# A change to a kernel

A Trainium2 kernel in Tile for eight cores. Each change is traced through the code before it is run; then its result is given, and at the end why.

## The inputs

From the reference program:

~~~python
kernel_name = 'mk_sandwich_d1_jaxref_r4_703b8e'
~~~

The reference program's inputs, by name, type and shape, before any split over the cores:

~~~text
L0_attn_u: bfloat16 [8, 2048, 256]
L0_attn_A_log: bfloat16 [64]
L0_attn_D: bfloat16 [256]
L0_attn_C_re: bfloat16 [256, 64]
L0_attn_C_im: bfloat16 [256, 64]
L0_attn_log_dt: bfloat16 [256]
L0_ffn_Wg: bfloat16 [8, 256]
L0_ffn_bg: bfloat16 [8]
L0_ffn_w1: bfloat16 [8, 512, 256]
L0_ffn_w2: bfloat16 [8, 256, 256]
~~~

## The kernel

This version passes the check below.

~~~python
import numpy as np
import concourse.bass as bass
import concourse.tile as tile
from concourse import mybir
F32 = mybir.dt.float32
F16 = mybir.dt.float16
BF16 = mybir.dt.bfloat16
ALU = mybir.AluOpType
ACTF = mybir.ActivationFunctionType
AX = mybir.AxisListType
PSUM = bass.MemoryType.PSUM
DRAM = bass.MemoryType.DRAM
GROUPS = [list(range(8))]
P = 128
NCH = 16
MC = 32
NS = 64
EPS = 1e-5
def input_shard_spec():
    ax = ("core_a", "core_b", "hbm")
    return {
        "L0_attn_u": (ax, None, None),
        "L0_attn_D": (ax,),
        "L0_attn_C_re": (ax, None),
        "L0_attn_log_dt": (ax,),
        "L0_ffn_w1": (ax, None, None),
        "L0_ffn_w2": (ax, None, None),
    }
def kernel(tc, ins, outs):
    nc = tc.nc
    out = outs[0]
    u = ins["L0_attn_u"]
    V, S, G, T = nc.vector, nc.scalar, nc.gpsimd, nc.tensor
    from contextlib import ExitStack
    with ExitStack() as es:
        cp = es.enter_context(tc.tile_pool(name="const", bufs=1))
        big = es.enter_context(tc.tile_pool(name="big", bufs=1))
        sm = es.enter_context(tc.tile_pool(name="small", bufs=3))
        wk = es.enter_context(tc.tile_pool(name="work", bufs=3))
        cvs = ExitStack()
        cv = cvs.enter_context(tc.tile_pool(name="conv", bufs=1))
        CW = 128 + 255 + 129 + 1 + 128 + 256
        cst = np.zeros((P, CW), np.float16)
        cst[:, 0:128] = np.eye(P)
        cst[np.arange(P), 128 + 127 - np.arange(P)] = 1.0
        cst[:, 383:512] = np.arange(129)[None, :]
        cst[:, 512] = -(127.0 - np.arange(P))
        cst[0, 513] = 1.0
        cst[0, 641 : 641 + 64] = 1.0
        cst[0, 641 + 128 + 64 : 641 + 256] = 1.0
        cst_t = nc.inline_tensor(cst, name="c_all")
        c16 = cp.tile([P, CW], F16, name="c16")
        xt = big.tile([P, NCH, 256], BF16, name="xt")
        prow = cp.tile([1, 128], BF16, name="prow")
        cd = cp.tile([MC, 2, NS], BF16, name="cd")
        S.dma_start(out=prow[:, 0:64], in_=ins["L0_attn_A_log"][:].rearrange("(o m) -> o m", o=1))
        S.dma_start(out=prow[:, 64:96], in_=ins["L0_attn_log_dt"][:].rearrange("(o m) -> o m", o=1))
        nc.sync.dma_start(out=xt[:, 0:4, :], in_=u[0, 0:512, :].rearrange("(c p) d -> p c d", p=P))
        G.dma_start(out=c16[:], in_=cst_t[:, :])
        S.dma_start(
            out=cd[:], in_=ins["L0_attn_C_re"][:, :].unsqueeze(1).to_broadcast([MC, 2, NS])
        )
        S.dma_start(out=prow[:, 96:128], in_=ins["L0_attn_D"][:].rearrange("(o m) -> o m", o=1))
        for g in range(1, 4):
            nc.sync.dma_start(
                out=xt[:, 4 * g : 4 * g + 4, :],
                in_=u[0, 512 * g : 512 * (g + 1), :].rearrange("(c p) d -> p c d", p=P),
            )
        w1n = cp.tile([P, 4, 256], BF16, name="w1n")
        nc.sync.dma_start(out=w1n[:], in_=ins["L0_ffn_w1"][0].rearrange("(b p) d -> p b d", p=P))
        w2n = cp.tile([P, 2, 256], BF16, name="w2n")
        nc.sync.dma_start(out=w2n[:], in_=ins["L0_ffn_w2"][0].rearrange("(b p) k -> p b k", p=P))
        wgn = cp.tile([8, 256], BF16, name="wgn")
        nc.sync.dma_start(out=wgn[:], in_=ins["L0_ffn_Wg"][:, :])
        bgb = cp.tile([P, 8], BF16, name="bgb")
        nc.sync.dma_start(out=bgb[:], in_=ins["L0_ffn_bg"][:].partition_broadcast(P))
        S.preload_act_table_set("natural_log_exp_and_others")
        idh = c16[:, 0:128]
        jbig = c16[:, 128:383]
        iota = c16[:, 383:512]
        row0 = c16[0:1, 513:641]
        half = [c16[0:1, 641:769], c16[0:1, 769:897]]
        eps_t = cp.tile([P, 1], F32, name="eps_t")
        V.memset(eps_t[:], EPS)
        ones = cp.tile([1, P], BF16, name="ones")
        V.memset(ones[:], 1.0)
        E1 = cv.tile([P, 16, 2, P], F16, name="E1")
        Gz = cv.tile([P, 16, 2, P], F16, name="Gz")
        AQ = cv.tile([P, 16, 8, 16], F32, name="AQ")
        aq = cv.tile([P, 16], F32, name="aq")
        um = cv.tile([P, 8, 17, MC], F16, name="um")
        T0 = cv.tile([P, MC, P], F16, name="T0")
        cnz = cv.tile([P, 16, 2], F16, name="cnz")
        V.memset(um[:, :, 0, :], 0.0)
        V.memset(E1[:, :, 0, 64:128], 0.0)
        V.memset(E1[:, :, 1, 0:64], 0.0)
        V.memset(Gz[64:128, :, 0, :], 0.0)
        V.memset(Gz[0:64, :, 1, :], 0.0)
        V.memset(AQ[:, :, :, 0:1], 0.0)
        V.memset(cnz[:], 0.0)
        def ln_consts(stats, n, want_nmr=True):
            sme = sm.tile([P, n], F32, name="sme")
            V.tensor_tensor(sme[:], stats[:, :, 1], stats[:, :, 4], op=ALU.add)
            dme = sm.tile([P, n], F32, name="dme")
            V.tensor_tensor(dme[:], stats[:, :, 1], stats[:, :, 4], op=ALU.subtract)
            vs = sm.tile([P, n], F32, name="vs")
            V.tensor_tensor(vs[:], stats[:, :, 2], stats[:, :, 5], op=ALU.add)
            d2 = sm.tile([P, n], F32, name="d2")
            V.scalar_tensor_tensor(d2[:], dme[:], 0.25, dme[:], op0=ALU.mult, op1=ALU.mult)
            var = sm.tile([P, n], F32, name="var")
            V.scalar_tensor_tensor(var[:], vs[:], 1.0 / 256, d2[:], op0=ALU.mult, op1=ALU.add)
            return sme, var
        def rstd_act(var, n):
            lv = sm.tile([P, n], F32, name="lv")
            S.activation(lv[:], var[:], ACTF.Ln, bias=eps_t[:])
            rs = sm.tile([P, n], F32, name="rs")
            S.activation(rs[:], lv[:], ACTF.Exp, scale=-0.5)
            return rs
        MAGIC = float(0x5F3759DF)
        def rstd_dve(var, n):
            v = sm.tile([P, n], F32, name="nv")
            V.tensor_scalar(v[:], var[:], EPS, None, op0=ALU.add)
            y = sm.tile([P, n], F32, name="ny")
            V.tensor_scalar(
                y[:].bitcast(mybir.dt.int32), v[:].bitcast(mybir.dt.int32), -0.5, MAGIC, op0=ALU.mult, op1=ALU.add
            )
            for _ in range(3):
                a = sm.tile([P, n], F32, name="na")
                V.scalar_tensor_tensor(a[:], y[:], -0.5, y[:], op0=ALU.mult, op1=ALU.mult)
                b = sm.tile([P, n], F32, name="nb")
                V.tensor_tensor(b[:], a[:], v[:], op=ALU.mult)
                y2 = sm.tile([P, n], F32, name="ny")
                V.scalar_tensor_tensor(y2[:], b[:], 1.5, y[:], op0=ALU.add, op1=ALU.mult)
                y = y2
            return y
        def neg_mean_rstd(sme, rs, n):
            nm = sm.tile([P, n], F32, name="nm")
            V.scalar_tensor_tensor(nm[:], sme[:], -0.5, rs[:], op0=ALU.mult, op1=ALU.mult)
            return nm
        ENG = mybir.EngineType
        ms = tc.manual_schedule(engines={ENG.PE, ENG.Activation, ENG.DVE})
        ms.__enter__()
        kp = cvs.enter_context(tc.tile_pool(name="kprep", bufs=1))
        kps_ = ExitStack()
        kpp = kps_.enter_context(tc.tile_pool(name="kps", bufs=1, space=PSUM))
        tpp = kps_.enter_context(tc.tile_pool(name="tpp", bufs=3, space=PSUM))
        pp = kpp.tile([P, 160], F32, name="pp")
        T.matmul(pp[:, 0:96], ones[:], prow[:, 0:96], start=True, stop=True)
        T.matmul(pp[0:64, 96:97], prow[:, 0:64], ones[:, 0:1], start=True, stop=True)
        T.matmul(pp[64:128, 96:97], prow[:, 0:64], ones[:, 0:1], start=True, stop=True)
        for h in range(2):
            T.matmul(
                pp[:, 97:113], half[h], prow[:, 64:96].rearrange("p (q h) -> p h q", h=2)[:, h, :],
                start=(h == 0), stop=(h == 1),
            )
        ep = kp.tile([P, 113], F32, name="ep")
        S.activation(ep[:], pp[:, 0:113], ACTF.Exp)
        lamb, dtb, lamc, dtp = ep[:, 0:64], ep[:, 64:96], ep[:, 96:97], ep[:, 97:113]
        neg = kp.tile([P, 1], F32, name="neg")
        G.tensor_copy(neg[:], c16[:, 512:513])
        idb = cp.tile([P, P], BF16, name="idb")
        G.tensor_copy(idb[:], idh)
        cwp = kpp.tile([P, MC + 16], BF16, name="cwp")
        ctp = cwp[:, 0:MC]
        T.transpose(ctp, cd[:].rearrange("m h n -> m (h n)"), idb[0:MC, 0:MC])
        nld = kp.tile([P, 16], F32, name="nld")
        Z = kp.tile([P, 16, 129], F32, name="Z")
        W = kp.tile([P, 16, 2, NS], F32, name="W")
        xs = cv.tile([P, 8, NCH, MC], F16, name="xs")
        wall = big.tile([P, 8, 1536], BF16, name="wall")
        wsrc = big.tile([P, 1536], BF16, name="wsrc")
        wps = kpp.tile([P, 12, P], BF16, name="wps")
        EX = kp.tile([P, 16, 129], F16, name="EX")
        kth = kp.tile([P, MC], F16, name="kth")
        wgT = cp.tile([P, 2, 8], F16, name="wgT")
        wgp = cwp[:, MC:].rearrange("p (h e) -> p h e", h=2)
        rs_, nm_, sv = {}, {}, {}
        def ln1_stats(g):
            st = sm.tile([P, 4, 6], F32, name="st1")
            for k in range(4):
                V.bn_stats(st[:, k, :], xt[:, 4 * g + k, :])
            sv[g] = ln_consts(st, 4)
        def ln1_rstd(g):
            rs_[g] = rstd_act(sv[g][1], 4)
        def ln1_nm(g):
            nm_[g] = neg_mean_rstd(sv[g][0], rs_[g], 4)
        def ln1_norm(g, k, eng):
            c = 4 * g + k
            dst = xs[:, :, c, :]
            src = xt[:, c, :].rearrange("p (s m) -> p s m", s=8)
            if eng == 0:
                V.tensor_scalar(dst, src, rs_[g][:, k : k + 1], nm_[g][:, k : k + 1], op0=ALU.mult, op1=ALU.add)
            else:
                S.activation(dst, src, ACTF.Identity, scale=rs_[g][:, k : k + 1], bias=nm_[g][:, k : k + 1])
        ln1_stats(0)
        ln1_rstd(0)
        V.tensor_scalar(nld[:], dtp, lamc, -1.0, op0=ALU.mult, op1=ALU.mult)
        G.tensor_tensor(
            Z[:],
            nld[:].unsqueeze(2).to_broadcast([P, 16, 129]),
            iota.unsqueeze(1).to_broadcast([P, 16, 129]),
            op=ALU.mult,
        )
        S.activation(aq[:], nld[:], ACTF.Exp, scale=128.0)
        ctv = ctp.rearrange("p (q h) -> p q h", h=2)
        V.tensor_copy(cnz[0:64, :, 0], ctv[0:64, :, 0])
        V.tensor_copy(cnz[64:128, :, 1], ctv[64:128, :, 1])
        ln1_stats(1)
        ln1_rstd(1)
        ln1_nm(0)
        ln1_norm(0, 0, 0)
        ln1_norm(0, 1, 0)
        ln1_norm(0, 2, 1)
        ln1_norm(0, 3, 1)
        G.tensor_tensor(
            W[:].rearrange("p q h n -> p (q h) n"),
            dtb.unsqueeze(2).to_broadcast([P, MC, NS]),
            lamb.unsqueeze(1).to_broadcast([P, MC, NS]),
            op=ALU.mult,
        )
        for h in range(2):
            for b in range(4):
                T.transpose(wps[:, 4 * h + b, :], w1n[:, b, 128 * h : 128 * h + 128], idb[:])
        for kb in range(2):
            for b in range(2):
                T.transpose(wps[:, 8 + 2 * kb + b, :], w2n[:, b, 128 * kb : 128 * kb + 128], idb[:])
        for h in range(2):
            T.transpose(wgp[:, h, :], wgn[:, 128 * h : 128 * h + 128], idb[0:8, 0:8])
        ln1_stats(2)
        ln1_rstd(2)
        ln1_nm(1)
        ln1_norm(1, 0, 0)
        ln1_norm(1, 1, 0)
        ln1_norm(1, 2, 1)
        ln1_norm(1, 3, 1)
        S.activation(EX[:, 0:8, :], Z[:, 0:8, :], ACTF.Exp)
        ln1_stats(3)
        ln1_rstd(3)
        ln1_nm(2)
        ln1_norm(2, 0, 0)
        ln1_norm(2, 1, 0)
        ln1_norm(2, 2, 0)
        ln1_norm(2, 3, 1)
        S.activation(EX[:, 8:16, :], Z[:, 8:16, :], ACTF.Exp)
        ln1_nm(3)
        ln1_norm(3, 0, 0)
        ln1_norm(3, 1, 0)
        ln1_norm(3, 2, 0)
        ln1_norm(3, 3, 1)
        kps = pp[:, 128:160]
        T.matmul(kps, row0, prow[:, 96:128], start=True, stop=False)
        for q in range(16):
            T.matmul(kps[:, 2 * q : 2 * q + 2], EX[:, q, 0:128], cnz[:, q, :], start=False, stop=(q == 15))
        V.tensor_copy(kth[:], kps)
        V.tensor_copy(wgT[:], wgp)
        S.activation(wsrc[:], wps[:].rearrange("p a b -> p (a b)"), ACTF.Copy)
        S.activation(E1[:, :, 0, 0:64], W[:, :, 0, :], ACTF.Exp, scale=neg[:])
        S.activation(E1[:, :, 1, 64:128], W[:, :, 1, :], ACTF.Exp, scale=neg[:])
        with tc.collective(replica_groups=GROUPS, shared_outs=[um[:], wall[:]], sems=2) as cx:
            i1 = cx.remote_dma_broadcast_einops(
                um[:, :, 1:17, :], xs[:], remote_sem=cx.sems[0], rearrange="R p S c m -> S p R c m"
            )
            i2 = cx.remote_dma_broadcast_einops(
                wall[:], wsrc[:], remote_sem=cx.sems[1], repeat="R p f -> S p R f"
            )
            cx.wait_inc(cx.sems[0], i1, acquire=[um[:]])
            cx.wait_inc(cx.sems[1], i2, acquire=[wall[:]])
        for q in range(16):
            G.tensor_copy(AQ[:, q, :, 1:16], aq[:, q : q + 1].unsqueeze(2).to_broadcast([P, 8, 15]))
        G.tensor_tensor(
            Gz[64:128, :, 1, :], EX[64:128, :, 1:129], cnz[64:128, :, 1:2].to_broadcast([64, 16, P]), op=ALU.mult
        )
        for ib in range(8):
            tps0 = tpp.tile([P, 16, MC], F32, name="tps0")
            for ii in range(16):
                i = 16 * ib + ii
                T.matmul(tps0[:, ii, :], jbig[:, 127 - i : 255 - i], kth[:], start=True, stop=True)
            dst = T0[:, :, 16 * ib : 16 * ib + 16].rearrange("p m i -> p i m")
            if ib % 2 == 0:
                V.tensor_copy(dst, tps0[:])
            else:
                S.activation(dst, tps0[:], ACTF.Copy)
            if ib == 4:
                V.tensor_tensor(
                    Gz[0:64, :, 0, :], EX[0:64, :, 1:129], cnz[0:64, :, 0:1].to_broadcast([64, 16, P]), op=ALU.mult
                )
        kps_.close()
        ys = cv.tile([P, 2, 8, 8, MC], F16, name="ys")
        yr = big.tile([P, 2, 8, 8, MC], F16, name="yr")
        with tc.tile_pool(name="vps", bufs=2, space=PSUM) as vpp, tc.tile_pool(name="yps", bufs=5, space=PSUM) as ypp:
            vt, yt, xt_ = {}, {}, {}
            def conv_v(g):
                vt[g] = vpp.tile([P, 4, P], F32, name="vp")
                for k in range(4):
                    q = 4 * g + k
                    for h in range(2):
                        T.matmul(
                            vt[g][:, k, :], E1[:, q, h, :], um[:, :, 0:16, 2 * q + h], start=(h == 0), stop=(h == 1)
                        )
            def conv_scan(g):
                sx = xt_[g] = wk.tile([P, 4, P], F16, name="sx")
                V.tensor_tensor_scan(
                    sx[:].rearrange("p k t -> p (k t)"),
                    AQ[:, 4 * g : 4 * g + 4].rearrange("p k b c -> p (k b c)"),
                    vt[g][:].rearrange("p k t -> p (k t)"),
                    0.0,
                    op0=ALU.mult,
                    op1=ALU.add,
                )
            def conv_y(g):
                for j in range(2):
                    yp = ypp.tile([P, 4, P], F32, name="yp")
                    for kk in range(4):
                        q, h = 4 * g + 2 * j + kk // 2, kk % 2
                        T.matmul(yp[:, kk, :], T0[:, 2 * q + h, :], um[:, :, 1:17, 2 * q + h], start=True, stop=False)
                        T.matmul(yp[:, kk, :], Gz[:, q, h, :], xt_[g][:, q - 4 * g, :], start=False, stop=True)
                    m0 = 8 * g + 4 * j
                    for cf in range(2):
                        dst = ys[:, cf, :, :, m0 : m0 + 4].rearrange("p b c m -> p m b c")
                        ysrc = yp[:].rearrange("p m (b f c) -> p m b f c", b=8, f=2)[:, :, :, cf, :]
                        if j == 0 or g < 2 or cf == 0:
                            S.activation(dst, ysrc, ACTF.Copy)
                        else:
                            V.tensor_copy(dst, ysrc)
            conv_v(0)
            conv_scan(0)
            conv_v(1)
            conv_scan(1)
            conv_y(0)
            conv_v(2)
            conv_scan(2)
            conv_y(1)
            conv_v(3)
            conv_scan(3)
            conv_y(2)
            conv_y(3)
            with tc.collective(replica_groups=GROUPS, shared_outs=[yr[:]], sems=2) as cx:
                inc = [
                    cx.remote_dma_broadcast_einops(
                        yr[:, pc], ys[:, pc], remote_sem=cx.sems[pc], rearrange="R p S c m -> S p R c m"
                    )
                    for pc in range(2)
                ]
                for pc in range(2):
                    cx.wait_inc(cx.sems[pc], inc[pc], acquire=[yr[:, pc]])
        cvs.close()
        late = es.enter_context(tc.tile_pool(name="late", bufs=1))
        t1 = late.tile([P, NCH, 256], F32, name="t1")
        xT = late.tile([P, 2, 2048], F16, name="xT")
        mine = late.tile([P, NCH, 256], BF16, name="mine")
        cres = cp.tile([P, NCH], F32, name="cres")
        ce = cp.tile([P, NCH, 8], F32, name="ce")
        mh = cp.tile([P, 16], F32, name="mh")
        G.memset(mh[:], -0.5)
        rk = cp.tile([P, 8], F32, name="rk")
        V.tensor_scalar(rk[:], iota[:, 0:8], -1.0, 8.0, op0=ALU.mult, op1=ALU.add)
        evp = es.enter_context(tc.tile_pool(name="evp", bufs=2))
        hps = es.enter_context(tc.tile_pool(name="hps", bufs=2, space=PSUM))
        ops_ = es.enter_context(tc.tile_pool(name="ops", bufs=2, space=PSUM))
        tps = es.enter_context(tc.tile_pool(name="tps", bufs=1, space=PSUM))
        def stats_(src, n):
            st = sm.tile([P, n, 6], F32, name="st%d" % n)
            for k in range(n):
                V.bn_stats(st[:, k, :], src(k))
                yield
            dme = sm.tile([P, n], F32, name="dme%d" % n)
            V.tensor_tensor(dme[:], st[:, :, 1], st[:, :, 4], op=ALU.subtract)
            vs = sm.tile([P, n], F32, name="vs%d" % n)
            V.scalar_tensor_tensor(vs[:], st[:, :, 2], 256.0 * EPS, st[:, :, 5], op0=ALU.add, op1=ALU.add)
            sme = sm.tile([P, n], F32, name="sme%d" % n)
            V.tensor_tensor(sme[:], st[:, :, 1], st[:, :, 4], op=ALU.add)
            yield
            d2 = sm.tile([P, n], F32, name="d2%d" % n)
            V.scalar_tensor_tensor(d2[:], dme[:], 0.25, dme[:], op0=ALU.mult, op1=ALU.mult)
            yield
            var = sm.tile([P, n], F32, name="var%d" % n)
            V.scalar_tensor_tensor(var[:], vs[:], 1.0 / 256, d2[:], op0=ALU.mult, op1=ALU.add)
            rs = sm.tile([P, n], F32, name="rs%d" % n)
            G.tensor_tensor(rs[:], var[:], mh[:, 0:n], op=ALU.pow)
            yield
            yield
            return sme, rs
        def stage(c0, n, fast):
            fh = c0 // 8
            sme, rs = yield from stats_(lambda k: yr[:, fh, :, (c0 + k) % 8, :], n)
            for k in range(n):
                c = c0 + k
                V.scalar_tensor_tensor(
                    t1[:, c, :].rearrange("p (r m) -> p r m", r=8),
                    yr[:, fh, :, c % 8, :],
                    rs[:, k : k + 1],
                    xt[:, c, :].rearrange("p (r m) -> p r m", r=8),
                    op0=ALU.mult,
                    op1=ALU.add,
                )
                yield
            V.scalar_tensor_tensor(cres[:, c0 : c0 + n], sme[:], -0.5, rs[:], op0=ALU.mult, op1=ALU.mult)
            sme, rs = yield from stats_(lambda k: t1[:, c0 + k, :], n)
            nm = neg_mean_rstd(sme, rs, n)
            yield
            xn = wk.tile([P, 4, 256], F16, name="xn")
            for k in range(n):
                if fast and k % 2:
                    V.tensor_scalar(
                        xn[:, k, :], t1[:, c0 + k, :], rs[:, k : k + 1], nm[:, k : k + 1], op0=ALU.mult, op1=ALU.add
                    )
                else:
                    S.activation(
                        xn[:, k, :], t1[:, c0 + k, :], ACTF.Identity, scale=rs[:, k : k + 1], bias=nm[:, k : k + 1]
                    )
                yield
            tp = tps.tile([P, 2, 512], F16, name="tp")
            for k in range(n):
                for h in range(2):
                    T.transpose(tp[:, h, 128 * k : 128 * k + 128], xn[:, k, 128 * h : 128 * h + 128], idh)
            yield
            for h in range(2):
                dst = xT[:, h, 128 * c0 : 128 * (c0 + n)]
                if fast and h:
                    V.tensor_copy(dst, tp[:, h, 0 : 128 * n])
                else:
                    S.activation(dst, tp[:, h, 0 : 128 * n], ACTF.Copy)
                yield
            lg = tps.tile([P, 4, 8], F32, name="lg")
            for k in range(n):
                for h in range(2):
                    T.matmul(
                        lg[:, k, :], xT[:, h, 128 * (c0 + k) : 128 * (c0 + k) + 128], wgT[:, h, :],
                        start=(h == 0), stop=(h == 1),
                    )
            yield
            sh = [P, n, 8]
            l1 = sm.tile(sh, F32, name="l1")
            V.tensor_tensor(l1[:], lg[:, 0:n, :], bgb[:].unsqueeze(1).to_broadcast(sh), op=ALU.add)
            yield
            sel, mx = [], []
            for r in range(2):
                m = sm.tile([P, n], F32, name="m%d" % r)
                V.tensor_reduce(m[:], l1[:], axis=AX.X, op=ALU.max)
                yield
                eq = sm.tile(sh, F32, name="eq%d" % r)
                V.tensor_tensor(eq[:], l1[:], m[:].unsqueeze(2).to_broadcast(sh), op=ALU.is_equal)
                yield
                V.tensor_tensor(eq[:], eq[:], rk[:].unsqueeze(1).to_broadcast(sh), op=ALU.mult)
                yield
                fm = sm.tile([P, n], F32, name="fm%d" % r)
                V.tensor_reduce(fm[:], eq[:], axis=AX.X, op=ALU.max)
                yield
                V.tensor_tensor(eq[:], eq[:], fm[:].unsqueeze(2).to_broadcast(sh), op=ALU.is_equal)
                yield
                sel.append(eq)
                mx.append(m)
                if r == 0:
                    l2 = sm.tile(sh, F32, name="l2")
                    V.scalar_tensor_tensor(l2[:], eq[:], -1e30, l1[:], op0=ALU.mult, op1=ALU.add)
                    l1 = l2
                    yield
            df = sm.tile([P, n], F32, name="df")
            V.tensor_tensor(df[:], mx[0][:], mx[1][:], op=ALU.subtract)
            yield
            th = sm.tile([P, n], F32, name="th")
            S.activation(th[:], df[:], ACTF.Tanh, scale=0.5)
            yield
            dif = sm.tile(sh, F32, name="dif")
            V.tensor_tensor(dif[:], sel[0][:], sel[1][:], op=ALU.subtract)
            sumv = sm.tile(sh, F32, name="sumv")
            V.tensor_tensor(sumv[:], sel[0][:], sel[1][:], op=ALU.add)
            yield
            V.tensor_tensor(dif[:], dif[:], th[:].unsqueeze(2).to_broadcast(sh), op=ALU.mult)
            yield
            V.tensor_tensor(dif[:], dif[:], sumv[:], op=ALU.add)
            yield
            V.tensor_scalar(ce[:, c0 : c0 + n, :], dif[:], 0.5, None, op0=ALU.mult)
            yield
        def finish(c0, n, acc):
            sme, rs = yield from stats_(lambda k: acc[:, k, :], n)
            nm = neg_mean_rstd(sme, rs, n)
            bb = sm.tile([P, n], F32, name="bb")
            V.tensor_tensor(bb[:], nm[:], cres[:, c0 : c0 + n], op=ALU.add)
            yield
            for k in range(n):
                ob = wk.tile([P, 256], F32, name="ob")
                S.activation(ob[:], acc[:, k, :], ACTF.Identity, scale=rs[:, k : k + 1], bias=bb[:, k : k + 1])
                G.tensor_tensor(mine[:, c0 + k, :], ob[:], t1[:, c0 + k, :], op=ALU.add)
                yield
            every = evp.tile([P, 8, 4, 256], BF16, name="every")
            with tc.collective(replica_groups=GROUPS, shared_outs=[every[:]], sems=1) as cx:
                i1 = cx.remote_dma_broadcast_einops(
                    every[:], mine[:, c0 : c0 + n, :], remote_sem=cx.sems[0], repeat="R p c d -> S p R c d"
                )
                cx.wait_inc(cx.sems[0], i1, acquire=[every[:]])
            for b in range(8):
                nc.sync.dma_start(
                    out=out[b, 128 * c0 : 128 * (c0 + n), :].rearrange("(c p) d -> p c d", p=P),
                    in_=every[:, b],
                )
            yield
        side = []
        def pull(n):
            while n > 0 and side:
                try:
                    next(side[0])
                    n -= 1
                except StopIteration:
                    side.pop(0)
        def drain_one():
            g_ = side.pop(0)
            for _ in g_:
                pass
        accs, at = {}, {}
        def w1_step(g, e):
            w1e = wall[:, e, 0:1024].rearrange("p (h f) -> p h f", h=2)
            a = at[(g, e)] = wk.tile([P, 2, 512], F16, name="a")
            for b in range(2):
                gp = hps.tile([P, 512], F32, name="gp")
                up = hps.tile([P, 512], F32, name="up")
                for o, dst in ((0, gp), (256, up)):
                    for h in range(2):
                        T.matmul(
                            dst[:], w1e[:, h, o + 128 * b : o + 128 * b + 128], xT[:, h, 512 * g : 512 * g + 512],
                            start=(h == 0), stop=(h == 1),
                        )
                sg = wk.tile([P, 512], F16, name="sg")
                S.activation(sg[:], gp[:], ACTF.Silu)
                V.tensor_tensor(a[:, b, :], sg[:], up[:], op=ALU.mult)
                pull(1)
        def w2_step(g, e):
            w2e = wall[:, e, 1024:1536].rearrange("p (k d) -> p k d", k=2)
            a = at.pop((g, e))
            if e == 0:
                accs[g] = wk.tile([P, 4, 256], F32, name="acc")
            acc = accs[g]
            for k2 in range(2):
                op = ops_.tile([P, 2, 256], F32, name="op")
                for j in range(2):
                    k = 2 * k2 + j
                    for kb in range(2):
                        T.matmul(
                            op[:, j, :], a[:, kb, 128 * k : 128 * k + 128], w2e[:, kb, :],
                            start=(kb == 0), stop=(kb == 1),
                        )
                for j in range(2):
                    k = 2 * k2 + j
                    cs = ce[:, 4 * g + k, e : e + 1]
                    if j == 1:
                        if e == 0:
                            S.activation(acc[:, k, :], op[:, j, :], ACTF.Copy, scale=cs)
                        else:
                            oc = wk.tile([P, 256], F32, name="oc")
                            S.activation(oc[:], op[:, j, :], ACTF.Copy, scale=cs)
                            G.tensor_tensor(acc[:, k, :], acc[:, k, :], oc[:], op=ALU.add)
                    elif e == 0:
                        V.tensor_scalar(acc[:, k, :], op[:, j, :], cs, None, op0=ALU.mult)
                    else:
                        V.scalar_tensor_tensor(
                            acc[:, k, :], op[:, j, :], cs, acc[:, k, :], op0=ALU.mult, op1=ALU.add
                        )
                    pull(1)
        side.append(stage(0, 4, True))
        drain_one()
        steps = [(g, e) for g in range(4) for e in range(8)]
        prev = None
        for g, e in steps:
            if e == 0 and g < 3:
                side.append(stage(4 * (g + 1), 4, False))
            w1_step(g, e)
            if prev is not None:
                w2_step(*prev)
                if prev[1] == 7:
                    side.insert(0, finish(4 * prev[0], 4, accs.pop(prev[0])))
            pull(2)
            if e == 7:
                while side:
                    drain_one()
            prev = (g, e)
        w2_step(*prev)
        side.append(finish(12, 4, accs.pop(3)))
        drain_one()
        ms.__exit__(None, None, None)
~~~

## The check

Each version is built for the chip and then run in the instruction-level simulator with its race detector on. The run must end, and the outputs must be finite and agree with the reference within bounds. A version can fail by a data race, a semaphore race, a deadlock, NaN or inf, wrong values, a read of memory that it has not written, or a refusal by the build. The simulator fills memory that was never written with NaN and refuses most reads of bytes that still belong to an earlier tile. Tile gives a tile its slot at its first write; tiles of one tag take their slots in the order in which the code first writes them, while other ready work may be reordered; a deadlock over slots is found when the kernel is built. The race detector takes semaphore waits and drains, with what follows from them, as order. Queue order serves between TensorE's matmuls and transposes, except in the row-tile case below; on another engine it does not order a compute instruction's write after an earlier compute instruction's read, whatever the distance. It also counts as data races, when nothing orders them, two engines on one PSUM bank and 32-partition quadrant, reads included; two matmuls from different row tiles of one tiling mode into one bank and quadrant; and two Pool instructions in which different Q7 cores both read or both write the same 16 partitions, the cores being counted from each operand's start partition. A wait on an engine's compute instruction covers its earlier compute instructions. Most reads of SBUF or PSUM bytes last written under another tensor's name are refused, padding included.

## Change 1, to the kernel above

~~~diff
--- before.py
+++ after.py
@@ -358,7 +358,7 @@
         hps = es.enter_context(tc.tile_pool(name="hps", bufs=2, space=PSUM))
         ops_ = es.enter_context(tc.tile_pool(name="ops", bufs=2, space=PSUM))
         tps = es.enter_context(tc.tile_pool(name="tps", bufs=1, space=PSUM))
-        def stats_(src, n):
+        def stats_(src, n, fast=False):
             st = sm.tile([P, n, 6], F32, name="st%d" % n)
             for k in range(n):
                 V.bn_stats(st[:, k, :], src(k))
@@ -377,12 +377,13 @@
             V.scalar_tensor_tensor(var[:], vs[:], 1.0 / 256, d2[:], op0=ALU.mult, op1=ALU.add)
             rs = sm.tile([P, n], F32, name="rs%d" % n)
             G.tensor_tensor(rs[:], var[:], mh[:, 0:n], op=ALU.pow)
-            yield
-            yield
+            for _ in range(0 if fast else 4):
+                yield
             return sme, rs
+        busy = []
         def stage(c0, n, fast):
             fh = c0 // 8
-            sme, rs = yield from stats_(lambda k: yr[:, fh, :, (c0 + k) % 8, :], n)
+            sme, rs = yield from stats_(lambda k: yr[:, fh, :, (c0 + k) % 8, :], n, fast)
             for k in range(n):
                 c = c0 + k
                 V.scalar_tensor_tensor(
@@ -395,7 +396,7 @@
                 )
                 yield
             V.scalar_tensor_tensor(cres[:, c0 : c0 + n], sme[:], -0.5, rs[:], op0=ALU.mult, op1=ALU.mult)
-            sme, rs = yield from stats_(lambda k: t1[:, c0 + k, :], n)
+            sme, rs = yield from stats_(lambda k: t1[:, c0 + k, :], n, fast)
             nm = neg_mean_rstd(sme, rs, n)
             yield
             xn = wk.tile([P, 4, 256], F16, name="xn")
@@ -409,17 +410,25 @@
                         xn[:, k, :], t1[:, c0 + k, :], ACTF.Identity, scale=rs[:, k : k + 1], bias=nm[:, k : k + 1]
                     )
                 yield
+            for _ in range(3):
+                yield
+            while busy:
+                yield
+            busy.append(c0)
             tp = tps.tile([P, 2, 512], F16, name="tp")
             for k in range(n):
                 for h in range(2):
                     T.transpose(tp[:, h, 128 * k : 128 * k + 128], xn[:, k, 128 * h : 128 * h + 128], idh)
-            yield
+            for _ in range(3):
+                yield
             for h in range(2):
                 dst = xT[:, h, 128 * c0 : 128 * (c0 + n)]
                 if fast and h:
                     V.tensor_copy(dst, tp[:, h, 0 : 128 * n])
                 else:
                     S.activation(dst, tp[:, h, 0 : 128 * n], ACTF.Copy)
+                yield
+            for _ in range(2):
                 yield
             lg = tps.tile([P, 4, 8], F32, name="lg")
             for k in range(n):
@@ -428,10 +437,12 @@
                         lg[:, k, :], xT[:, h, 128 * (c0 + k) : 128 * (c0 + k) + 128], wgT[:, h, :],
                         start=(h == 0), stop=(h == 1),
                     )
-            yield
+            for _ in range(3):
+                yield
             sh = [P, n, 8]
             l1 = sm.tile(sh, F32, name="l1")
             V.tensor_tensor(l1[:], lg[:, 0:n, :], bgb[:].unsqueeze(1).to_broadcast(sh), op=ALU.add)
+            busy.pop()
             yield
             sel, mx = [], []
             for r in range(2):
@@ -460,6 +471,7 @@
             yield
             th = sm.tile([P, n], F32, name="th")
             S.activation(th[:], df[:], ACTF.Tanh, scale=0.5)
+            yield
             yield
             dif = sm.tile(sh, F32, name="dif")
             V.tensor_tensor(dif[:], sel[0][:], sel[1][:], op=ALU.subtract)
@@ -497,15 +509,14 @@
             yield
         side = []
         def pull(n):
-            while n > 0 and side:
-                try:
-                    next(side[0])
-                    n -= 1
-                except StopIteration:
-                    side.pop(0)
-        def drain_one():
-            g_ = side.pop(0)
-            for _ in g_:
+            for _ in range(n):
+                for w in side[:2]:
+                    if next(w, 0) == 0:
+                        side.remove(w)
+        def drain(w):
+            while w in side:
+                pull(1)
+            for _ in w:
                 pass
         accs, at = {}, {}
         def w1_step(g, e):
@@ -556,24 +567,22 @@
                             acc[:, k, :], op[:, j, :], cs, acc[:, k, :], op0=ALU.mult, op1=ALU.add
                         )
                     pull(1)
-        side.append(stage(0, 4, True))
-        drain_one()
+        stages = [stage(4 * g, 4, g == 0) for g in range(4)]
+        drain(stages[0])
+        side.extend(stages[1:])
         steps = [(g, e) for g in range(4) for e in range(8)]
         prev = None
         for g, e in steps:
-            if e == 0 and g < 3:
-                side.append(stage(4 * (g + 1), 4, False))
+            if e == 0:
+                drain(stages[g])
             w1_step(g, e)
             if prev is not None:
                 w2_step(*prev)
                 if prev[1] == 7:
                     side.insert(0, finish(4 * prev[0], 4, accs.pop(prev[0])))
-            pull(2)
-            if e == 7:
-                while side:
-                    drain_one()
             prev = (g, e)
         w2_step(*prev)
         side.append(finish(12, 4, accs.pop(3)))
-        drain_one()
+        while side:
+            drain(side[0])
         ms.__exit__(None, None, None)
~~~

### Trace

1. Hunks in order.
- `stats_` gains `fast`; after the Pool `pow` it yields 0 or 4 times instead of 2. Tags `st4 dme4 vs4 sme4 d24 var4 rs4`, pool `sm`, bufs=3.
- A Python list `busy`; `stage` passes `fast` on.
- `stage`: 3 yields, then `while busy: yield`, then `busy.append(c0)` ahead of `tp`; more yields around `tp` and `lg` (pool `tps`, bufs=1, PSUM); `busy.pop()` after the `l1` add; one more yield after Tanh.
- `pull(n)` now advances the first two workers of `side` each time; `drain_one` becomes `drain(w)`.
- Main loop: all four stages are created at once, `stages[0]` is drained, the others go into `side`; `drain(stages[g])` at `e == 0`; `pull(2)` and the drain at `e == 7` are gone.
- Tail: `while side: drain(side[0])`.
No operand, shape, pool, bank or semaphore is new; only the code order changes.

2. Python mechanics. A plain `yield` gives None, and `next(w, 0) == 0` is false for None and true only on exhaustion, so `side.remove(w)` runs exactly at the end. The loop iterates over the copy `side[:2]`, so removal skips nobody. `drain(stages[0])` finds it absent from `side` and runs `for _ in w` to the end; `busy` is empty, gets 0, then pops it. A later drain of an exhausted generator does nothing. With `fast` true, `range(0)` still leaves a generator because of the earlier yields, and `return sme, rs` reaches `yield from`.

3. Yield counts for a non-fast stage. `stats_`: 4 bn, 1, 1, 4 = 10. `t1`: 14. `cres` and the second `stats_`: 24. `nm`: 25. `xn`: 29, plus 3 = 32. Call 33 takes `busy` and issues the transposes, yields 33-35; the `dst` copies 36-37; 38-39; `lg` in call 40, yields 40-42; call 43 does `l1` and pops; the top-2 loop 44-54; `df` 55; Tanh 56-57; then 58-61. Call 62 ends it. A finish: 10, `bb` 11, `ob` 12-15, collective 16, and call 17 ends it.

4. Schedule. Group 0: `(0,0)` has 2 pulls, `(0,1)` to `(0,7)` have 2 + 4 each, so 44. Stages 1 and 2 both run from the start. At pull 33 stage 1 takes `busy`; stage 2 spins for pulls 33-42. At pull 43 stage 1, first in the list, pops, and stage 2 acquires in the same pull. At `(1,0)` `drain(stages[1])` pulls 45-62 and stage 1 ends; stage 2 stands at 52. `w1_step(1,0)` and `w2_step(0,7)` give 6 pulls: stage 2 at 58, stage 3 at 6. Then finish 0 goes in front, so stage 3 is paused. Stage 2 ends in the fourth pull after that; stage 3 resumes in the fifth.
Group 1 then has 42 pulls: finish 0 ends at 17 and stage 3 reaches 44. The remaining calls fall in group 2 beside finish 1.

5. Can the spin on `busy` go on for ever? The holder would have to be out of the first two entries while nothing ahead ends. The only paused stage is stage 3, and it is at call 6, before the append. A finish never takes `busy`. Stage 3 reaches call 33 after stage 2 has ended. No endless Python loop is formed.

6. Is the bufs=1 `tp` or `lg` allocated while its previous tile still has accesses to come in code order? That would be a slot deadlock if such an access stands behind work that waits for the new tile's first write, since PE, ACT and DVE keep code order. Stage 2's `tp` transposes come at pull 43; stage 1's last `tp` read was at pull 37. Stage 2's `lg` comes at pull 50; stage 1's only `lg` read, `V.tensor_tensor(l1[:], lg[:, 0:n, :], ...`, precedes `busy.pop()`. So the flag covers exactly the live range of both tiles.

7. Do two interleaved workers exceed the three slots of an `sm` tag? Longest lives first. `sme4` and `rs4`: first pair from calls 5 and 7 to `cres` in call 15; second pair from calls 19 and 21, `rs4` to the last `xn` in call 29. The allocation order is s1a, s2a, s1b, s2b; s2b at call 19 needs s1a's slot, whose last use is call 15. Two are live at most.
Stage 3 paused at 6 holds `sme4`, `vs4`, `d24`; its `st4` and `dme4` are already finished with. Finish 0 writes `st4` in its first four pulls and `vs4`, `sme4` in the fifth; stage 3 reads its own `vs4` in that same pull. That makes two live. Finish 0's `rs4` lives from its call 7 to 15, beside stage 3's first `rs4`; stage 3's second comes at call 21, which is pull 19, after the finish. At most two live again.

8. The other tags. `nm` is live from call 25 to 29, at most two. `eq0`, as `sel[0]`, lives from about call 45 to 58; stages 1 and 2 run ten calls apart, so two. `m0`, `l1`, `l2`, `eq1`, `th`, `dif`, `sumv` live no longer. `xn` in `wk`: stage 2 holds one while spinning, stage 1 another; stage 3's comes after both were transposed. `acc`: acc(g) lives until finish(g) has issued its bn and `ob`, 16 pulls into the 48 of a group, beside acc(g+1). `every` has four allocations in two slots, each finish ending before the next is inserted.

9. Are consumers still behind their producers without the `e == 7` drain? `w1_step(g, 0)` reads `xT[:, h, 512 * g : ...]`; `drain(stages[g])` stands just before it. `w2_step(g, ...)` reads `ce[:, 4 * g + k, ...]`, the last thing that stage writes, so also drained. `finish(c0)` reads `cres` and `t1` of the same chunks. Stages 1 to 3 write disjoint chunks of `t1`, `cres`, `xT`, `ce`. The last finish is drained by the tail loop, so `out` is complete. Nothing is read unwritten.

10. Races and banks. PSUM: gp 2, up 2, op 2, tp 1, lg 1, eight banks as before. `tp` is written by TensorE and read by ACT, and for stage 0 by DVE too; the dependencies and slot releases are tracked by Tile, which issues every semaphore. The Trainium skill (PSUM) warns of any two engines on one bank and quadrant; two stages never hold `tp` or `lg` together, by `busy`, and other tiles own other banks. No manual wait was removed; the removed blocks were Python pacing only. Pool operands all start at partition 0, so each core keeps its own 16 partitions.

11. The collectives in `finish` keep their order 0, 4, 8, 12 on all cores, all cores running one program, and a finish is never interleaved with another finish. How `wait_inc` places its waits is not printed; its order among the other finishes is unaltered.

12. Weighing. Every moved access still depends only on code before it, no tag exceeds its slots, and arithmetic per tile is unaltered. The riskiest new access is stage 2's `tp` and `lg` write while stage 1 is active, closed by `while busy: yield` with `busy.pop()` after the `l1` add. The forecast is a pass; the remaining doubt is a slot wait in code not printed.

Verdict before the run: it passes the check (chance of passing: 90 in 100).

### Result

The version passed the check.

## Why change 1 passed

A near version deadlocked:

~~~text
concourse.bass_interp.DeadlockException: Deadlock detected!
Tile tp_1082 (needed by I-1083, InstMatmult from kernel.py::417) is waiting for a slot of tag 'tp' (without tag= or offset=, a tile's tag is its name) of pool 'tps' (bufs=1); all of that tag's slots are held by tp_1073.
If the tiles on a line above must be live at the same time, raise bufs= for their tag or give some of them another tag.
Core 0, ins I-1084, InstMatmult from kernel.py::417 deadlocked waiting for instruction I-1083, InstMatmult from kernel.py::417 to start in instruction I-1084
[cut]
~~~

From that version to this one:

~~~diff
--- before.py
+++ after.py
@@ -381,4 +381,5 @@
                 yield
             return sme, rs
+        busy = []
         def stage(c0, n, fast):
             fh = c0 // 8
@@ -412,4 +413,7 @@
             for _ in range(3):
                 yield
+            while busy:
+                yield
+            busy.append(c0)
             tp = tps.tile([P, 2, 512], F16, name="tp")
             for k in range(n):
@@ -439,4 +443,5 @@
             l1 = sm.tile(sh, F32, name="l1")
             V.tensor_tensor(l1[:], lg[:, 0:n, :], bgb[:].unsqueeze(1).to_broadcast(sh), op=ALU.add)
+            busy.pop()
             yield
             sel, mx = [], []
@@ -510,6 +515,6 @@
                         side.remove(w)
         def drain(w):
-            if w in side:
-                side.remove(w)
+            while w in side:
+                pull(1)
             for _ in w:
                 pass
~~~

The place most easily broken is the single `tp` slot of `tps` (bufs=1), now that `for w in side[:2]` advances two stages together. The passing kernel before the change advanced only `side[0]`, so one stage ended before the next began.

Without `busy`, stages 1 and 2 both reach call 33 in pull 33, the first pull of `w1_step(0, 6)`. Stage 2's transposes then stand on TensorE before stage 1's `tp` copies, which come in pulls 36 and 37. Between them stand the b=1 `gp` matmuls on TensorE and their Silu on ScalarE. TensorE waits for the slot, the Silu waits for matmuls queued behind that wait, and the releasing copy queues behind the Silu: a cycle. The message shows the wait: `tp_1082` waits while `tp_1073` holds the slot. That these are stages 2 and 1 is likely; it names no stage.

`while busy:` with `busy.append(c0)` holds stage 2 until pull 43, where stage 1 issues its `l1` add, the only read of `lg`, and `busy.pop()` follows. By then every access to stage 1's `tp` and `lg` is in the code.

The rule, from the code and the message: under `manual_schedule` a bufs=1 tile's last reader must not stand behind work that waits for the next tile's first write.

On a chip. No chip run of this version is shown, and a pass in the simulator leaves that open.

The trace in hindsight. The forecast was right. Step 6 decided it, with step 5 excluding an endless spin.

Step 4, "The remaining calls fall in group 2 beside finish 1": calls 45 to 50 run in that group's first six pulls, before finish 1 is inserted; only 51 to 62 run beside it.

Step 8, "16 pulls into the 48 of a group": finish is inserted after six pulls and reads `acc` last in its call 15, so pull 21. Two of three slots still suffice.

Step 10, "Pool operands all start at partition 0": `Gz[64:128, :, 1, :]` starts at 64, though outside the change.

Step 11 rested on left-out lines: `wait_inc` itself holds no engine here, and the later accesses of `every` wait. The pass settles the doubt over slot waits for the simulator.

To carry over. When a change interleaves generators that share a bufs=1 tile under a manual schedule, check in code order that each tile's last read is issued before the next tile's first write. Check also that any Python flag covers that whole range and that its holder always keeps advancing.
